# A change to a kernel

A Trainium2 kernel in raw Bass. Each change is traced through the code before it is run; then its result is given, and at the end why.

## The inputs

From the reference program:

~~~python
kernel_name = 'mk_sandwich_d1_jaxref_r8_5a1ea3'
~~~

The reference program's inputs, by name, type and shape:

~~~text
L0_attn_x: float32 [8, 512, 128]
L0_attn_ln_gamma: float32 [128]
L0_attn_ln_beta: float32 [128]
L0_attn_w_qkv: float32 [128, 3072]
L0_attn_w_out: float32 [1024, 128]
L0_ffn_centroids: float32 [8, 128]
L0_ffn_ln_g: float32 [8, 128]
L0_ffn_ln_b: float32 [8, 128]
L0_ffn_w1: float32 [8, 512, 128]
L0_ffn_b1: float32 [8, 512]
L0_ffn_w2: float32 [8, 128, 512]
L0_ffn_b2: float32 [8, 128]
~~~

## The kernel

This version passes the check below. Parts that the changes do not touch are left out, as marked.

~~~python
from contextlib import ExitStack
import numpy as np
import concourse.bass as bass
from concourse import mybir
F32 = mybir.dt.float32
F32R = mybir.dt.float32r
I32 = mybir.dt.int32
U32 = mybir.dt.uint32
ALU = mybir.AluOpType
ACT = mybir.ActivationFunctionType
AX = mybir.AxisListType
B, N, D = 8, 512, 128
H, DH = 16, 64
E, F = 8, 512
P = 128
EPS = 1e-5
SCALE = DH ** -0.5
NP = H // 2
PAIRS = B * NP
KT = N // P
TILES = B * KT
HALF = DH // 2
WC = 2 * P
FC = F // P
LEAD = 3
FIRST_PAIR = -4
# ... lines 27 to 64 stand in the diff
    if n < 0:
        return early.get(n, ())
    return (n + 8,) if n + 8 < PAIRS else ()
def v_made(n):
    return sum(len(v_groups(i)) for i in range(FIRST_PAIR, n))
def clamp(v, top):
    return max(0, min(v, top))
def extra(n):
    b, q = n // NP, n % NP
    if q == 4 and 1 <= b + 2 < B:
        return "x", b + 2
    if q == 0 and 0 <= b - 2 < B:
        return "rank", b - 2
    kind = {3: "o", 6: "xs", 7: "aff"}.get(q)
    return (kind, b - 1) if kind and 0 <= b - 1 < B else None
def max_of(s):
# ... lines 81 to 87 stand in the diff
    with ctx:
        def sem(name):
            return ctx.enter_context(nc.semaphore(name))
        def keep(name, shape, dt=F32):
            return ctx.enter_context(nc.sbuf_tensor(name, shape, dt))
        ident = keep("ident", [P, P])
        ones = keep("ones", [P, P])
        upper = keep("upper", [P, P])
        ones_r = keep("ones_r", [P, P], F32R)
        gbs = keep("gbs", [P, 2])
        minus_half = keep("minus_half", [P, 8])
# ... lines 99 to 118 stand in the diff
        neg_mean = keep("neg_mean", [P, KT])
        var_in = keep("var_in", [P, 2, KT])
        rs = keep("rs", [P, 2, KT])
        nb = keep("nb", [P, 2, KT])
        pst6 = keep("pst6", [P, KT, 6])
        pmv = keep("pmv", [P, KT, 2])
# ... lines 125 to 131 left out
        ra = keep("ra", [P, KT, E])
        rb = keep("rb", [P, KT, E])
        rk = keep("rk", [P, KT + 1, E])
        first = keep("first", [P, KT])
        ohz = keep("ohz", [P, 2 * KT + 1, E])
        oh = ohz[:, KT:2 * KT, :]
        posf = keep("posf", [P, KT])
        pos = keep("pos", [P, KT], U32)
        vals = keep("vals", [P, 2, KT, H * DH])
        late = vals[:, 0, :, :].rearrange("p k n -> p (k n)")
# ... lines 142 to 149 stand in the diff
        wqk_all = at("wqk_all", [P, 2, NP * WC], F32R)
        probs = at("probs", [P, 2, KT, 2, N])
        psums = at("psums", [P, 2, 2, N])
        qk = at("qk", [P, 2, 2, N])
        qk_hi = at("qk_hi", [P, 3, 2, N], F32R)
        qk_lo = at("qk_lo", [P, 2, 2, N], F32R)
        rope_c = at("rope_c", [P, 2, 2, N])
        rope_s = at("rope_s", [P, 2, N])
        rope_w = at("rope_w", [P, 2, N])
        xt = at("xt", [P, N])
        xt_hi = at("xt_hi", [P, 2, N], F32R)
        xt_lo = at("xt_lo", [P, 2, N], F32R)
        xraw = at("xraw", [P, 2, KT, D])
        xn = at("xn", [P, KT, D])
        wv_all = at("wv_all", [P, 2, H * DH], F32R)
        wo_all = at("wo_all", [P, NP, D])
        cs = at("cs", [P, 2, N])
        mxp = at("mxp", [P, 2, KT, P])
        negm = at("negm", [P, 2, N], F32R)
        osb = at("osb", [P, 3, N])
        den_sb = at("den_sb", [P, N])
# ... lines 171 to 173 left out
        rden = at("rden", [P, N])
        onorm = at("onorm", [P, N])
        ot = at("ot", [P, N])
        asb = at("asb", [P, KT, D])
        tm = at("tm", [P, KT, D])
        xq = at("xq", [P, KT, D])
        xst = at("xst", [P, N])
        w_land = probs[:, 0, :, :, :].rearrange("p k h n -> p (k h n)")[:, 0:NP * WC]
# ... lines 182 to 186 left out
        w2s = ff("w2s", [P, E, FC, D])
        rows_in = ff("rows_in", [P, NR, ROW])
        xte = ff("xte", [P, NB, P])
        hcol = ff("hcol", [P, NB, FC, P])
        yrow = ff("yrow", [P, NB, D])
        ores = ff("ores", [P, NB, D])
        fst = ff("fst", [P, NB, 8])
        frs = ff("frs", [P, NB, 2])
        ffn.close()
        bank = [ctx.enter_context(nc.psum_tensor(f"bank{i}", [P, 512], F32)) for i in range(4)]
        st_ps = ctx.enter_context(nc.psum_tensor("st_ps", [P, 2, N], F32))
        mx_ps = ctx.enter_context(nc.psum_tensor("mx_ps", [P, 2, N], F32))
        scr0, scr1, o_ps, out_ps = bank
        h_ps = (mx_ps, st_ps)
        z_ps = o_ps[:, 0:D]
# ... lines 202 to 264 left out
        aff_mm = sem("aff_mm")
        aff_read = sem("aff_read")
        q_mx = sem("q_mx")
        q_ea = sem("q_ea")
        q_oh = sem("q_oh")
# ... lines 270 to 281 stand in the diff
        f_t = sem("f_t")
        f_xte = sem("f_xte")
        f_h = sem("f_h")
        f_r0 = sem("f_r0")
        f_r1 = sem("f_r1")
        f_z = sem("f_z")
# ... lines 288 to 294 stand in the diff
        f_out = [sem(f"f_out{w}") for w in range(NB)]
        def ge(eng, s, v):
            if v is None or isinstance(v, int) and v <= 0:
                return
            eng.wait_ge(s, v)
        def halves(h):
# ... lines 301 to 307 stand in the diff
        x_b = x.rearrange("b (t p) d -> b p t d", p=P)
        out_rows = out.rearrange("b n d -> (b n) d")
        block = ctx.enter_context(nc.Block())
        @block.sync
        def _(sp):
# ... lines 313 to 329 left out
            def rden_in_(m):
                ge(sp, o_norm, m)
                sp.wait_ge(rden_out, 16 * (m + 1))
                for h in range(2):
                    sp.dma_start(rden[halves(h), :], rden_row[h:h + 1, :].to_broadcast([DH, N])).then_inc(rden_in, 16)
# ... lines 335 to 342 left out
            for c in range(4):
                sp.dma_start(w_land[:, c * N:(c + 1) * N], wqk[:, c * N:(c + 1) * N]).then_inc(s_wqk[c], 16)
                if c == 0:
                    sp.dma_start(cs[:, :, :], rope.rearrange("c p n -> p c n")).then_inc(s_const, 16)
            sp.dma_start(wv_land, wv).then_inc(s_wv, 16)
            load_x(1)
# ... lines 349 to 374 stand in the diff
                sp.dma_start(w1st[:, t % NW, :], w1x[bass.ds(e, 1)].rearrange("o p c -> p (o c)")).then_inc(f_w1[t % NW], 16)
            for n in range(FIRST_PAIR, LAST_PAIR):
                b, q = n // NP, n % NP
                m = n - 2
                if q == 1 and 0 <= n and b + 2 < B:
                    load_x(b + 2)
                if q == 2 and 1 <= b <= B:
# ... lines 382 to 392 left out
                if n == 57:
                    sp.wait_ge(av_done, 7 * NP)
                    sp.dma_start(b2s[:, :, :], b2.rearrange("(o e) d -> o e d", o=1).to_broadcast([P, E, D])).then_inc(s_ew, 16)
# ... lines 396 to 401 left out
            for t in range(sum(len(loads_at(n)) for n in range(FIRST_PAIR, LAST_PAIR)), SLOTS):
                load_slot(t)
            for t in range(SLOTS - NB, SLOTS):
                sent(sp, t)
        @block.gpsimd
        def _(pool):
            g = nc.gpsimd
            order = [0]
            def link(ins):
                order[0] += 1
                ins.then_inc(s_gc, 1)
                pool.wait_ge(s_gc, order[0])
            g.memset(ident[:, :], 0.0)
            g.memset(upper[:, :], 1.0)
            g.memset(minus_half[:, :], -0.5)
            g.memset(eps[:, :], EPS)
            link(g.memset(ones[:, :], 1.0))
            g.affine_select(out=ident[:, :], in_=ident[:, :], compare_op=ALU.not_equal, fill=1.0,
                            base=0, pattern=[[-1, P]], channel_multiplier=1).then_inc(s_gconst, 1)
            def rstd_x(b):
                pool.wait_ge(p_v, 2 * KT * (b + 1))
                ge(pool, p_xn, KT * b)
                g.tensor_scalar(pneg[:, :], pmv[:, :, 0], -1.0, None, ALU.mult)
                g.tensor_scalar(pvar[:, :], pmv[:, :, 1], 1.0 + EPS, EPS * EPS, ALU.mult, ALU.add).then_inc(p_g, 1)
                pool.wait_ge(p_g, 2 * b + 1)
                g.tensor_tensor(prs[:, :], pvar[:, :], minus_half[:, 0:KT], ALU.pow).then_inc(p_g, 1)
                pool.wait_ge(p_g, 2 * b + 2)
                g.tensor_tensor(pnb[:, :], pneg[:, :], prs[:, :], ALU.mult).then_inc(p_rstd, 1)
            rstd_x(0)
            g.affine_select(out=upper[:, :], in_=upper[:, :], compare_op=ALU.is_gt, fill=0.0,
                            base=0, pattern=[[1, P]], channel_multiplier=-1)
            def iota(ap, step, cm=0, base_=0):
                return g.iota(ap, [[step, ap.shape[-1]]], base=base_, channel_multiplier=cm,
                              allow_small_or_imprecise_dtypes=True)
            g.memset(pay[:, :, :], 0.0)
            g.memset(fill[:, :], 0.0).then_inc(r_p, 1)
# ... lines 438 to 446 stand in the diff
            iota(part[:, :], 1, cm=1).then_inc(s_gconst, 1)
            def low_x(b):
                pool.wait_ge(p_hi, b + 1)
                g.tensor_tensor(xt_lo[:, b % 2, :], xt[:, :], xt_hi[:, b % 2, :].bitcast(F32), ALU.subtract).then_inc(p_lo, 1)
            def low_weights(c):
                pool.wait_ge(s_whi, c + 1)
                cols = slice(c * N, (c + 1) * N)
                g.tensor_tensor(wqk_all[:, 1, cols], w_land[:, cols], wqk_all[:, 0, cols].bitcast(F32),
                                ALU.subtract).then_inc(s_wlo, 1)
            def low_wv(c):
                pool.wait_ge(s_vhi, c + 1)
                cols = slice(c * N, (c + 1) * N)
                g.tensor_tensor(wv_all[:, 1, cols], wv_land[:, cols], wv_all[:, 0, cols].bitcast(F32),
                                ALU.subtract).then_inc(s_vlo, 1)
# ... lines 461 to 467 left out
            def add_rope(j):
                pool.wait_ge(swap_in, 64 * (j + 1))
                ge(pool, lo_done, j - 1)
                g.tensor_tensor(qk[:, j % 2, :, :], rope_c[:, j % 2, :, :], rope_w[:, :, :], ALU.add).then_inc(rope_added, 1)
            def add_probs(n, half):
                ge(pool, den_mm, n)
                pool.wait_ge(exp_done, 4 * n + 2 * half + 2)
                g.tensor_tensor(psums[:, half, :, :], probs[:, n % 2, 2 * half, :, :], probs[:, n % 2, 2 * half + 1, :, :],
                                ALU.add).then_inc(pool_sum, 1)
            def normalise(m):
# ... lines 478 to 480 left out
                g.tensor_tensor(onorm[:, :], osb[:, m % 3, :], rden[:, :], ALU.mult).then_inc(o_norm, 1)
            def rstd_a(b):
                pool.wait_ge(q_v, 4 * KT * b + 2 * KT)
                g.tensor_scalar(neg_mean[:, :], mv[:, :, 0], -1.0, None, ALU.mult)
                g.tensor_scalar(var_in[:, 0, :], mv[:, :, 1], EPS, None, ALU.add).then_inc(q_g, 1)
                pool.wait_ge(q_g, 4 * b + 1)
                g.tensor_tensor(rs[:, 0, :], var_in[:, 0, :], minus_half[:, 0:KT], ALU.pow).then_inc(q_g, 1)
                pool.wait_ge(q_g, 4 * b + 2)
                g.tensor_tensor(nb[:, 0, :], neg_mean[:, :], rs[:, 0, :], ALU.mult).then_inc(a_rstd, 1)
            def add_x1(b):
# ... lines 491 to 493 left out
                g.tensor_tensor(pay[:, :, X1:X1 + D], xq[:, :, :], tm[:, :, :], ALU.add).then_inc(x1_done, 1)
            def rstd_s(b):
                pool.wait_ge(q_v, 4 * KT * b + 4 * KT)
                both = neg_mean[:, :].rearrange("p (o t) -> p o t", o=1).to_broadcast([P, 2, KT])
                g.tensor_scalar(neg_mean[:, :], mv[:, :, 0], -1.0, None, ALU.mult)
                g.tensor_scalar(var_in[:, 0, :], mv[:, :, 1], EPS, None, ALU.add)
                g.tensor_scalar(var_in[:, 1, :], mv[:, :, 1], 1.0 + EPS, EPS * EPS, ALU.mult, ALU.add).then_inc(q_g, 1)
                pool.wait_ge(q_g, 4 * b + 3)
                g.tensor_tensor(rs[:, :, :], var_in[:, :, :], minus_half[:, :].rearrange("p (o t) -> p o t", o=2), ALU.pow)\
                 .then_inc(q_g, 1)
                pool.wait_ge(q_g, 4 * b + 4)
                g.tensor_tensor(nb[:, :, :], both, rs[:, :, :], ALU.mult).then_inc(x_rstd, 1)
            def scatter(b):
# ... lines 507 to 521 stand in the diff
                    g.tensor_tensor(ores[:, before, :], yrow[:, before, :], rows_in[:, (t - 1) % NR, X1:X1 + D], ALU.add)\
                     .then_inc(f_res, 1)
                    pool.wait_ge(f_res, t)
                    g.indirect_dma_start(out=out_rows,
                                         out_offset=bass.IndirectOffsetOnAxis(
                                             ap=rows_in[:, (t - 1) % NR, TOKEN:TOKEN + 1].bitcast(U32), axis=0),
                                         in_=ores[:, before, :], in_offset=None, bounds_check=B * N - 1,
                                         oob_is_err=False).then_inc(f_out[before], 16)
            for n in range(FIRST_PAIR, LAST_PAIR):
                b, q = n // NP, n % NP
# ... lines 532 to 535 left out
                if q == 3 and 0 <= b and b + 2 < B:
                    rstd_x(b + 2)
                if q == 4 and 0 <= b - 1 < B:
                    rstd_a(b - 1)
                if q == 5 and 0 <= b + 2 < B and b + 2 >= 1:
                    low_x(b + 2)
                if 0 <= n < PAIRS:
                    add_probs(n, 0)
                if q == 1 and 0 <= b - 2 < B:
                    scatter(b - 2)
                if q == 5 and 0 <= b - 1 < B:
                    rstd_s(b - 1)
                if 0 <= n + LEAD < PAIRS:
# ... lines 549 to 560 stand in the diff
                step(t)
        @block.scalar
        def _(act):
            a = nc.scalar
            def high_weights(c):
                act.wait_ge(s_wqk[c], 16)
                cols = slice(c * N, (c + 1) * N)
                a.activation(wqk_all[:, 0, cols], w_land[:, cols], ACT.Copy).then_inc(s_whi, 1)
            def high_wv(c):
                act.wait_ge(s_wv, 16)
                cols = slice(c * N, (c + 1) * N)
                a.activation(wv_all[:, 0, cols], wv_land[:, cols], ACT.Copy).then_inc(s_vhi, 1)
            def norm_x(b):
                act.wait_ge(p_rstd, b + 1)
                ge(act, p_tr, b)
                for t in range(KT):
                    a.activation(xn[:, t, :], xraw[:, b % 2, t, :], ACT.Identity, bias=pnb[:, t:t + 1],
                                 scale=prs[:, t:t + 1]).then_inc(p_xn, 1)
            def turn_x(b):
# ... lines 580 to 583 left out
                a.activation(xt[:, :], scr1[:, :], ACT.Identity, bias=gbs[:, 1:2], scale=gbs[:, 0:1]).then_inc(p_xt, 1)
            def high_x(b):
                act.wait_ge(p_xt, b + 1)
                ge(act, qk_proj, 2 * NP * (b - 1))
                ge(act, v_proj, NP * (b - 1))
                a.activation(xt_hi[:, b % 2, :], xt[:, :], ACT.Copy).then_inc(p_hi, 1)
            def copy_v(G):
                act.wait_ge(v_proj, G + 1)
                b, half, t = G // 8, G % 8 // KT, G % KT
                ge(act, av_done, NP * (b - 1))
                a.activation(vals[:, b % 2, t, half * N:(half + 1) * N], scr0[:, :], ACT.Copy).then_inc(v_read, 1)
# ... lines 595 to 617 left out
            def copy_out(b):
                act.wait_ge(out_mm, NP * (b + 1))
                ge(act, o_tr, b)
                a.activation(ot[:, :], out_ps[:, :], ACT.Copy).then_inc(ot_done, 1)
            def copy_a(b):
                act.wait_ge(o_tr, b + 1)
                a.activation(asb[:, :, :], scr1[:, :].rearrange("p (t d) -> p t d", d=D), ACT.Copy).then_inc(a_copied, 1)
            def norm_a(b):
# ... lines 626 to 628 left out
                for t in range(KT):
                    a.activation(tm[:, t, :], asb[:, t, :], ACT.Identity, bias=nb[:, 0, t:t + 1],
                                 scale=rs[:, 0, t:t + 1]).then_inc(tm_done, 1)
            def norm_s(b):
                act.wait_ge(x_rstd, b + 1)
                for t in range(KT):
                    a.activation(pay[:, t, XS:XS + D], pay[:, t, X1:X1 + D], ACT.Identity, bias=nb[:, 0, t:t + 1],
                                 scale=rs[:, 0, t:t + 1]).then_inc(xs_done, 1)
            def norm_h(b):
                for t in range(KT):
                    a.activation(pay[:, t, XH:XH + D], pay[:, t, X1:X1 + D], ACT.Identity, bias=nb[:, 1, t:t + 1],
# ... lines 640 to 646 left out
                a.activation(ea[:, :], am[:, :], ACT.Exp, scale=-1.0).then_inc(q_ea, 1)
            def step(t):
                if 0 <= t + 2 < SLOTS:
                    u, w = (t + 2) % NB, (t + 2) % NW
                    act.wait_ge(f_t, t + 3)
                    act.wait_ge(f_w1[w], 16 * ((t + 2) // NW + 1))
# ... lines 653 to 664 stand in the diff
            norm_x(0)
            act.wait_ge(s_gconst, 1)
            a.activation(ones_r[:, :], ones[:, :], ACT.Copy).then_inc(s_onesr, 1)
            turn_x(0)
            high_x(0)
            high_wv(0)
# ... lines 671 to 674 left out
            for n in range(FIRST_PAIR, LAST_PAIR):
                b, q = n // NP, n % NP
# ... lines 677 to 679 left out
                if q == 5 and 1 <= b + 2 < B:
# ... lines 681 to 688 left out
                if q == 3 and 0 <= b - 1 < B:
                    copy_out(b - 1)
                if q == 6 and 0 <= b - 1 < B:
                    norm_s(b - 1)
                if q == 0 and 0 <= b - 2 < B:
# ... lines 694 to 700 left out
                if q == 4 and 0 <= b - 1 < B:
                    norm_a(b - 1)
                if q == 6 and 0 <= b - 1 < B:
# ... lines 704 to 706 left out
                if q == 6 and 0 <= b - 1 < B:
                    copy_xs(b - 1)
                if q == 3 and 0 <= b - 1 < B:
                    copy_a(b - 1)
                if q == 4 and 1 <= b + 2 < B:
                    turn_x(b + 2)
                if q == 3 and 0 <= b and b + 2 < B:
# ... lines 714 to 719 left out
        def _(dve):
            v = nc.vector
            steps = [0]
            def link(ins):
                steps[0] += 1
                ins.then_inc(r_v, 1)
                dve.wait_ge(r_v, steps[0])
            def stats_of(tiles_, six, two, own, done):
                for t in range(KT):
                    v.bn_stats(six[:, t, :], tiles_[t]).then_inc(own, 1)
                dve.wait_ge(own, done + KT)
                for t in range(KT):
                    v.bn_aggr(two[:, t, :], six[:, t, :]).then_inc(own, 1)
# ... lines 733 to 740 left out
            def stats_s(b):
                dve.wait_ge(x1_done, b + 1)
                stats_of([pay[:, t, X1:X1 + D] for t in range(KT)], st6, mv, q_v, 4 * KT * b + 2 * KT)
            def rope_products(j, t):
# ... lines 745 to 748 left out
                v.tensor_tensor(rope_s[:, t, :], ps[:, :], cs[:, 1, :], ALU.mult).then_inc(rope_read, 1)
                v.tensor_tensor(rope_c[:, j % 2, t, :], ps[:, :], cs[:, 0, :], ALU.mult).then_inc(rope_read, 1)
            def low_qk(j):
                dve.wait_ge(hi_done, j + 1)
                ge(dve, st_mm, 4 * (j - 1))
                v.tensor_tensor(qk_lo[:, j % 2, :, :], qk[:, j % 2, :, :], qk_hi[:, j % 3, :, :].bitcast(F32),
                                ALU.subtract).then_inc(lo_done, 1)
            def maxima(j, qt):
# ... lines 757 to 759 left out
                v.tensor_reduce(mxp[:, j % 2, qt, 0:P:DH], mx_ps[:, :, :], AX.X, ALU.max).then_inc(max_read, 1)
            def recip(m):
                dve.wait_ge(den8_in, 16 * (m + 1))
                ge(dve, rden_out, 16 * m)
                v.tensor_reduce(dsum[:, :], den8[:, :, :].rearrange("p a c -> p c a"), AX.X, ALU.add).then_inc(den_added, 1)
                dve.wait_ge(den_added, m + 1)
                v.reciprocal(rden8[:, :], dsum[:, :]).then_inc(den_recip, 1)
            def over(ap, n):
                return ap.rearrange("p (e o) -> p e o", o=1).to_broadcast([P, ap.shape[-1], n])
            def under(ap, n):
                return ap.rearrange("p (o e) -> p o e", o=1).to_broadcast([P, n, ap.shape[-1]])
            def choose(b):
# ... lines 772 to 774 left out
                v.tensor_reduce(am[:, :], af[:, :, :], AX.X, ALU.max).then_inc(q_mx, 1)
                dve.wait_ge(q_mx, b + 1)
                link(v.tensor_tensor(ra[:, :, :], af[:, :, :], over(am[:, :], E), ALU.is_lt))
                link(v.scalar_tensor_tensor(out=rb[:, :, :], in0=ra[:, :, :], scalar=float(2 * E),
                                            in1=under(iota8[:, :], KT), op0=ALU.mult, op1=ALU.add))
                link(v.tensor_reduce(first[:, :], rb[:, :, :], AX.X, ALU.min))
                v.tensor_tensor(oh[:, :, :], under(iota8[:, :], KT), over(first[:, :], E), ALU.is_equal).then_inc(q_oh, 1)
# ... lines 782 to 817 stand in the diff
                    link(v.tensor_tensor(a0, a0, a1, ALU.mult))
                    link(v.tensor_tensor(a1, a0, under(iota8[:, :], count), ALU.mult))
# ... lines 820 to 854 stand in the diff
            stats_x(1)
            dve.wait_ge(s_const, 32)
            dve.wait_ge(s_gconst, 2)
            v.tensor_tensor(tri[:, :, :], over(iota8[:, :], E), under(iota8[:, :], E), ALU.is_ge)
            for n in range(FIRST_PAIR, LAST_PAIR):
                b, q = n // NP, n % NP
                for kt in range(KT):
# ... lines 862 to 870 left out
                    if kt == 2 and q == 2 and 0 <= b and b + 2 < B:
                        stats_x(b + 2)
                    if kt == 1 and q == 4 and 0 <= b - 1 < B:
                        stats_a(b - 1)
                    if kt == 1 and q == 5 and 0 <= b - 1 < B:
                        stats_s(b - 1)
                    if kt == 3 and q == 7 and 0 <= b - 1 < B:
                        choose(b - 1)
                    if kt == 3 and q == 0 and 0 <= b - 2 < B:
# ... lines 880 to 887 left out
        def _(pe):
            t_ = nc.tensor
            def extra_read(n):
                last = next((extra(i) for i in range(n - 1, FIRST_PAIR - 1, -1) if extra(i)), None)
                if last:
                    kind, b = last
                    s = {"x": p_xt, "o": a_copied, "xs": xst_done, "aff": aff_read, "rank": rank_read}[kind]
# ... lines 895 to 897 left out
            def turn_x(b):
                pe.wait_ge(p_xn, KT * (b + 1))
                for t in range(KT):
                    ins = t_.transpose(scr1[:, t * P:(t + 1) * P], xn[:, t, :], ident[:, :])
                ins.then_inc(p_tr, 1)
            def project(ps, j, kind):
                b, c0 = j // NP, j % NP * WC + kind * P
                hi, lo = wqk_all[:, 0, c0:c0 + P], wqk_all[:, 1, c0:c0 + P]
                t_.matmul(ps[:, :], lo, xt_hi[:, b % 2, :], start=True, stop=False)
                t_.matmul(ps[:, :], hi, xt_lo[:, b % 2, :], start=False, stop=False)
                t_.matmul(ps[:, :], hi, xt_hi[:, b % 2, :], start=False, stop=True).then_inc(qk_proj, 1)
            def project_q(n):
                j = n + LEAD
                pe.wait_ge(p_lo, j // NP + 1)
                pe.wait_ge(s_wlo, j % NP // 2 + 1)
# ... lines 913 to 921 left out
            def project_v(n, G):
# ... lines 923 to 927 left out
                toks, cols = slice(t * P, (t + 1) * P), slice(half * N, (half + 1) * N)
                t_.matmul(scr0[:, :], xt_hi[:, b % 2, toks], wv_all[:, 1, cols], start=True, stop=False)
                t_.matmul(scr0[:, :], xt_lo[:, b % 2, toks], wv_all[:, 0, cols], start=False, stop=False)
                t_.matmul(scr0[:, :], xt_hi[:, b % 2, toks], wv_all[:, 0, cols], start=False, stop=True).then_inc(v_proj, 1)
            def max_scores(j, qt):
                pe.wait_ge(hi_done, j + 1)
                ge(pe, max_read, 4 * j + qt)
                for h in range(2):
                    ins = t_.matmul(mx_ps[:, h, :], qk_hi[halves(h), j % 3, 0, qt * P:(qt + 1) * P], qk_hi[halves(h), j % 3, 1, :],
                                    start=True, stop=True)
                ins.then_inc(max_mm, 1)
            def turn_max(n):
# ... lines 940 to 945 left out
                for k in range(KT):
                    ins = t_.transpose(scr1[:, k * P:(k + 1) * P], mxp[:, j % 2, k, :], ident[:, :])
                ins.then_inc(t_done, 1)
            def scores(n, kt):
# ... lines 950 to 955 left out
                for h in range(2):
                    t_.matmul(st_ps[:, h, :], lo[halves(h), 1, ks], hi[halves(h), 0, :], start=True, stop=False)
                for h in range(2):
                    t_.matmul(st_ps[:, h, :], hi[halves(h), 1, ks], lo[halves(h), 0, :], start=False, stop=False)
                for h in range(2):
                    t_.matmul(st_ps[:, h, :], hi[halves(h), 1, ks], hi[halves(h), 0, :], start=False, stop=False)
                for h in range(2):
                    ins = t_.matmul(st_ps[:, h, :], ones_r[halves(h), :], negm[halves(h), n % 2, :], start=False, stop=True)
                ins.then_inc(st_mm, 1)
            def weigh(n, kt):
                b, p = n // NP, n % NP
# ... lines 967 to 970 left out
                for h in range(2):
                    c0 = (2 * p + h) * DH
                    ins = t_.matmul(o_ps[halves(h), :], vals[:, b % 2, kt, c0:c0 + DH], probs[:, n % 2, kt, h, :],
                                    start=(kt == 0), stop=(kt == KT - 1))
                if kt == KT - 1:
                    ins.then_inc(av_done, 1)
            def denominators(n):
# ... lines 978 to 982 left out
                for a in range(2):
                    for h in range(2):
                        c0 = (2 * a + h) * HALF
                        ins = t_.matmul(scr1[c0:c0 + HALF, :], ones[:, 0:HALF], psums[:, a, h, :], start=True, stop=True,
                                        tile_position=(0, c0))
                ins.then_inc(den_mm, 1)
            def project_out(m):
                b, p = m // NP, m % NP
# ... lines 991 to 993 left out
                t_.matmul(out_ps[:, :], wo_all[:, p, :], onorm[:, :], start=(p == 0), stop=(p == NP - 1)).then_inc(out_mm, 1)
            def turn_out(b):
                pe.wait_ge(ot_done, b + 1)
                for t in range(KT):
                    ins = t_.transpose(scr1[:, t * P:(t + 1) * P], ot[:, t * P:(t + 1) * P], ident[:, :])
                ins.then_inc(o_tr, 1)
            def turn_xs(b):
                pe.wait_ge(xs_done, KT * (b + 1))
                for t in range(KT):
                    ins = t_.transpose(scr1[:, t * P:(t + 1) * P], pay[:, t, XS:XS + D], ident[:, :])
                ins.then_inc(xs_tr, 1)
            def affinities(b):
                pe.wait_ge(xst_done, b + 1)
                for t in range(KT):
                    ins = t_.matmul(scr1[:, t * E:(t + 1) * E], xst[:, t * P:(t + 1) * P], cts[:, :], start=True, stop=True)
                ins.then_inc(aff_mm, 1)
            def ranks(b):
                pe.wait_ge(q_oh, b + 1)
                flat = ohz[:, :, :].rearrange("p t e -> p (t e)")
                for d in range(KT + 1):
                    ins = t_.matmul(scr1[:, 0:(KT + 1) * E], (ones if d else upper)[:, :], flat[:, (KT - d) * E:(2 * KT + 1 - d) * E],
                                    start=(d == 0), stop=(d == KT))
                ins.then_inc(rank_mm, 1)
            def step(t):
                if 0 <= t + 2 < SLOTS:
                    at_ = (t + 2) % NR
                    pe.wait_ge(f_rows[at_], 16 * ((t + 2) // NR + 1))
# ... lines 1021 to 1023 left out
                    t_.transpose(scr0[:, 0:P], rows_in[:, at_, XH:XH + D], ident[:, :]).then_inc(f_t, 1)
                if 0 <= t + 1 < SLOTS:
                    u, w = (t + 1) % NB, (t + 1) % NW
                    pe.wait_ge(f_xte, t + 2)
                    ge(pe, f_r0, t)
                    ge(pe, f_r1, t)
                    if t + 1 == 0:
                        pe.wait_ge(max_read, KT * PAIRS)
                        pe.wait_ge(exp_done, KT * PAIRS)
                    for c in range(FC):
                        ins = t_.matmul(h_ps[(t + 1) % 2][:, c // 2, c % 2 * P:(c % 2 + 1) * P], w1st[:, w, c * P:(c + 1) * P],
                                        xte[:, u, :], start=True, stop=True)
                    ins.then_inc(f_h, 1)
                if 0 <= t < SLOTS:
                    u = t % NB
                    e = pe.value_load(texp[0:1, t:t + 1], min_val=0, max_val=E - 1)
                    pe.wait_ge(f_r0, t + 1)
                    pe.wait_ge(f_r1, t + 1)
                    ge(pe, f_u, t)
                    if t == 0:
                        pe.wait_ge(o_copied, PAIRS)
                        pe.wait_ge(s_ew, 16 * 9)
                    for c in range(FC):
                        t_.matmul(z_ps, hcol[:, u, c, :], w2s[:, bass.ds(e, 1), c, :].rearrange("p o d -> p (o d)"),
                                  start=(c == 0), stop=False)
                    t_.matmul(z_ps, ident[:, :], b2s[:, bass.ds(e, 1), :].rearrange("p o d -> p (o d)"),
                              start=False, stop=True).then_inc(f_z, 1)
# ... lines 1051 to 1055 left out
            for n in range(FIRST_PAIR, LAST_PAIR):
                for kt in range(KT):
# ... lines 1058 to 1073 left out
                    if kt == 3 and extra(n):
                        kind, b = extra(n)
# ... lines 1076 to 1079 left out
                        if kind == "x":
                            turn_x(b)
                        if kind == "o":
                            turn_out(b)
                        if kind == "xs":
                            turn_xs(b)
                        if kind == "aff":
                            affinities(b)
                        if kind == "rank":
# ... lines 1089 to 1099 left out
def rope_constants():
    inv_freq = (1.0 / 10000.0 ** (np.arange(0, DH, 2, dtype=np.float32) / np.float32(DH))).astype(np.float32)
    at = np.maximum(np.arange(N) - 1, 0).astype(np.float32)
    angle = at[None, :] * inv_freq[:, None]
    cos, sin = np.cos(angle), np.sin(angle)
    tables = np.zeros((2, P, N), np.float32)
# ... lines 1106 to 1108 left out
def kernel(L0_attn_x, L0_attn_ln_gamma, L0_attn_ln_beta, L0_attn_w_qkv, L0_attn_w_out, L0_ffn_centroids,
# ... lines 1110 to 1112 left out
    w = np.asarray(L0_attn_w_qkv).reshape(D, 3, NP, 2, DH)
    parts = (np.asarray(L0_ffn_w1).transpose(0, 2, 1), np.asarray(L0_ffn_b1).reshape(E, FC, P).transpose(0, 2, 1),
             np.asarray(L0_ffn_ln_g).reshape(E, D, 1), np.asarray(L0_ffn_ln_b).reshape(E, D, 1))
    w1x = np.concatenate(parts, axis=2)
    arrays = {
        "x": np.asarray(L0_attn_x),
        "wqk": w[:, 0:2].transpose(0, 2, 1, 3, 4).reshape(D, NP * WC),
        "wv": w[:, 2].reshape(D, H * DH),
        "wo": np.asarray(L0_attn_w_out).reshape(NP, 2 * DH, D).transpose(1, 0, 2).reshape(2 * DH, NP * D),
        "rope": rope_constants(),
        "gb": np.stack([np.asarray(L0_attn_ln_gamma), np.asarray(L0_attn_ln_beta)], axis=1),
# ... lines 1124 to 1130 left out
    args = [nc.dram_tensor(k, a.shape, mybir.dt.from_np(a.dtype), kind="ExternalInput").ap() for k, a in arrays.items()]
# ... lines 1132 to 1134 left out
~~~

## The check

Each version is built for the chip and then run in the instruction-level simulator with its race detector on. The run must end, and the outputs must be finite and agree with the reference within bounds. A version can fail by a data race, a semaphore race, a deadlock, NaN or inf, wrong values, a read of memory that it has not written, or a refusal by the build. The simulator fills memory that was never written with NaN and refuses most reads of bytes that still belong to an earlier tile. The race detector takes semaphore waits and drains, with what follows from them, as order. Queue order serves between TensorE's matmuls and transposes, except in the row-tile case below; on another engine it does not order a compute instruction's write after an earlier compute instruction's read, whatever the distance. It also counts as data races, when nothing orders them, two engines on one PSUM bank and 32-partition quadrant, reads included; two matmuls from different row tiles of one tiling mode into one bank and quadrant; and two Pool instructions in which different Q7 cores both read or both write the same 16 partitions, the cores being counted from each operand's start partition. A wait on an engine's compute instruction covers its earlier compute instructions. Most reads of SBUF or PSUM bytes last written under another tensor's name are refused, padding included.

## Change 1, to the kernel above

~~~diff
--- before.py
+++ after.py
@@ -27,38 +27,31 @@
 LAST_PAIR = PAIRS + 11
 XH, XS, X1, ALPHA, TOKEN, ROW = 0, D, 2 * D, 3 * D, 3 * D + 1, 3 * D + 4
 NO_TOKEN = 1 << 20
-ROUNDS = ((0, B),)
-R_SLOTS = [(b1 - b0) * KT + E - 1 for b0, b1 in ROUNDS]
-R_CAP = [(b1 - b0) * N + P for b0, b1 in ROUNDS]
-R_FIRST = [sum(R_SLOTS[:r]) for r in range(len(ROUNDS))]
-SLOTS = sum(R_SLOTS)
+ROUNDS = ((B, TILES + E - 1),)
+SLOTS = TILES + E - 1
+R_FIRST = [0] + [upto for b1, upto in ROUNDS[:-1]]
+R_COUNT = [upto - first for first, (b1, upto) in zip(R_FIRST, ROUNDS)]
+CAP = B * N + P
+DUMMY = E * CAP
 W1C = F + FC + 2
 NR, NW, NB = 8, 4, 4
-def round_of(b):
-    return next(r for r, (b0, b1) in enumerate(ROUNDS) if b0 <= b < b1)
 def round_of_slot(t):
     return max(r for r in range(len(ROUNDS)) if R_FIRST[r] <= t)
+PER = 2
 def steps_at(n):
     if len(ROUNDS) == 1 or n < PAIRS:
         return range(0)
     top = R_FIRST[-1] - 2
-    return range(-2, 0) if n == PAIRS else range(min(3 * (n - PAIRS - 1), top), min(3 * (n - PAIRS), top))
+    return range(min(PER * (n - PAIRS) - 2, top), min(PER * (n - PAIRS + 1) - 2, top))
 def steps_after():
     done = [t for n in range(PAIRS, LAST_PAIR) for t in steps_at(n)]
     return range(done[-1] + 1 if done else -2, SLOTS + 1)
 def table_at(n, kt):
-    for r, (b0, b1) in enumerate(ROUNDS):
+    for r, (b1, upto) in enumerate(ROUNDS):
         if b1 < B and kt == 3 and b1 * NP + 10 <= n < b1 * NP + 14:
             return r, n - b1 * NP - 10
         if b1 == B and n in (PAIRS + 9, PAIRS + 10) and kt % 2 == 0:
             return r, 2 * (n - PAIRS - 9) + kt // 2
-    return None
-def fills_at(n):
-    for r, (b0, b1) in enumerate(ROUNDS):
-        first = b1 * NP + (11 if b1 < B else 9)
-        each = 2 if b1 < B else 4
-        if first <= n < first + E // each:
-            return r, range(each * (n - first), each * (n - first + 1))
     return None
 def v_groups(n):
     early = {-3: (0, 1), -2: (2, 3, 4), -1: (5, 6, 7)}
@@ -81,7 +74,7 @@
     j, qt = (s + 7) // KT, (s + 7) % KT
     return (j, qt) if 0 <= j < PAIRS else None
 def sandwich_program(nc, x, wqk, wv, wo, rope, gb, cent_t, w1x, w2t, b2, out):
-    rows = [nc.dram_tensor(f"rows{r}", (E * cap + P, ROW), F32, kind="Internal").ap() for r, cap in enumerate(R_CAP)]
+    rows = nc.dram_tensor("rows", (DUMMY + P, ROW), F32, kind="Internal").ap()
     den_row = nc.dram_tensor("den_row", (4, N), F32, kind="Internal").ap()
     rden_row = nc.dram_tensor("rden_row", (2, N), F32, kind="Internal").ap()
     ctx = ExitStack()
@@ -99,20 +92,21 @@
         eps = keep("eps", [P, 1])
         cts = keep("cts", [P, E])
         pay = keep("pay", [P, KT, ROW])
-        base = keep("base", [P, len(ROUNDS), E])
+        base = keep("base", [P, E])
+        taken = keep("taken", [P, E])
+        filled = keep("filled", [P, E], I32)
         token = keep("token", [P, TILES])
         iota8 = keep("iota8", [P, E])
-        first_row = keep("first_row", [P, len(ROUNDS), E])
+        first_row = keep("first_row", [P, E])
         iota128 = keep("iota128", [P, TILES])
-        iotas = keep("iotas", [P, max(R_SLOTS)])
+        iotas = keep("iotas", [P, max(R_COUNT)])
         tri = keep("tri", [P, E, E])
         em = keep("em", [P, E, E])
-        ex = keep("ex", [P, 5, E])
-        sl = keep("sl", [P, 3, max(R_SLOTS)])
+        ex = keep("ex", [P, 8, E])
+        sl = keep("sl", [P, 3, max(R_COUNT)])
         texp = keep("texp", [P, SLOTS], I32)
         tdest = keep("tdest", [P, SLOTS], I32)
         fill = keep("fill", [P, ROW])
-        fpos = keep("fpos", [P, len(ROUNDS), E], U32)
         part = keep("part", [P, 1])
         st6 = keep("st6", [P, KT, 6])
         mv = keep("mv", [P, KT, 2])
@@ -142,8 +136,8 @@
         w1st = late[:, 0:NW * W1C].rearrange("p (w c) -> p w c", c=W1C)
         b2s = late[:, NW * W1C:NW * W1C + E * D].rearrange("p (e d) -> p e d", d=D)
         cmp = late[:, NW * W1C + E * D:NW * W1C + E * D + E * TILES].rearrange("p (e t) -> p e t", t=TILES)
-        sa0 = late[:, 3400:3400 + max(R_SLOTS) * E].rearrange("p (s e) -> p s e", e=E)
-        sa1 = late[:, 3720:3720 + max(R_SLOTS) * E].rearrange("p (s e) -> p s e", e=E)
+        sa0 = late[:, 3400:3400 + max(R_COUNT) * E].rearrange("p (s e) -> p s e", e=E)
+        sa1 = late[:, 3720:3720 + max(R_COUNT) * E].rearrange("p (s e) -> p s e", e=E)
         attn = ExitStack()
         def at(name, shape, dt=F32):
             return attn.enter_context(nc.sbuf_tensor(name, shape, dt))
@@ -270,12 +264,12 @@
         rank_mm = sem("rank_mm")
         rank_read = sem("rank_read")
         q_route = sem("q_route")
-        q_scat = [sem(f"q_scat{r}") for r in range(len(ROUNDS))]
-        s_fpos = sem("s_fpos")
+        q_scat = sem("q_scat")
+        s_filled = sem("s_filled")
         s_route = sem("s_route")
         r_v = sem("r_v")
         r_p = sem("r_p")
-        s_fill = [sem(f"s_fill{r}") for r in range(len(ROUNDS))]
+        s_fill = sem("s_fill")
         s_dummy = sem("s_dummy")
         f_rows = [sem(f"f_rows{w}") for w in range(NR)]
         f_w1 = [sem(f"f_w1{w}") for w in range(NW)]
@@ -288,7 +282,7 @@
         f_u = sem("f_u")
         f_bn = sem("f_bn")
         f_stat = sem("f_stat")
-        f_g = sem("f_g")
+        f_sq = sem("f_sq")
         f_rstd = sem("f_rstd")
         f_norm = sem("f_norm")
         f_res = sem("f_res")
@@ -301,7 +295,7 @@
             return slice(h * DH, (h + 1) * DH)
         def scattered(eng, b):
             if b >= 0:
-                eng.wait_ge(q_scat[round_of(b)], 16 * KT * (b + 1 - ROUNDS[round_of(b)][0]))
+                eng.wait_ge(q_scat, 16 * KT * (b + 1))
         def sent(eng, t):
             if t >= 0:
                 eng.wait_ge(f_out[t % NB], 16 * (t // NB + 1))
@@ -349,26 +343,31 @@
             sp.dma_start(wo_all[:, :, :], wo.rearrange("q (p d) -> q p d", d=D)).then_inc(s_wo, 16)
             sp.dma_start(cts[:, :], cent_t).then_inc(s_cts, 16)
             sp.wait_ge(r_p, 2)
-            for r in range(len(ROUNDS)):
-                sp.dma_start(rows[r][E * R_CAP[r]:E * R_CAP[r] + P, :], fill[:, :]).then_inc(s_dummy, 16)
+            sp.dma_start(rows[DUMMY:DUMMY + P, :], fill[:, :]).then_inc(s_dummy, 16)
             def loads_at(n):
                 if len(ROUNDS) == 1 or n < PAIRS - 1:
                     return range(0)
                 top = R_FIRST[-1]
-                return range(0, 2) if n == PAIRS - 1 else range(min(2 + 3 * (n - PAIRS), top), min(5 + 3 * (n - PAIRS), top))
+                first = 2 + PER * (n - PAIRS)
+                return range(0, 2) if n == PAIRS - 1 else range(min(first, top), min(first + PER, top))
             def load_slot(t):
                 r = round_of_slot(t)
                 if t == R_FIRST[r]:
-                    b0, b1 = ROUNDS[r]
+                    b1, upto = ROUNDS[r]
+                    if b1 == B:
+                        sp.wait_ge(s_filled, 1)
+                        for e in range(E):
+                            end = sp.value_load(filled[0:1, e:e + 1], min_val=0, max_val=DUMMY - P)
+                            sp.dma_start(rows[bass.ds(end, P), :], fill[:, :]).then_inc(s_fill, 16)
+                        sp.wait_ge(s_fill, 16 * E)
                     sp.wait_ge(s_route, r + 1)
-                    sp.wait_ge(q_scat[r], 16 * KT * (b1 - b0))
-                    sp.wait_ge(s_fill[r], 16 * E)
-                    sp.wait_ge(s_dummy, 16 * len(ROUNDS))
+                    sp.wait_ge(q_scat, 16 * KT * b1)
+                    sp.wait_ge(s_dummy, 16)
                     sp.wait_ge(av_done, PAIRS - 1)
                     sp.wait_ge(pool_sum, 2 * (PAIRS - 1))
-                at_row = sp.value_load(tdest[0:1, t:t + 1], min_val=0, max_val=E * R_CAP[r])
+                at_row = sp.value_load(tdest[0:1, t:t + 1], min_val=0, max_val=DUMMY)
                 sent(sp, t - NR)
-                sp.dma_start(rows_in[:, t % NR, :], rows[r][bass.ds(at_row, P), :]).then_inc(f_rows[t % NR], 16)
+                sp.dma_start(rows_in[:, t % NR, :], rows[bass.ds(at_row, P), :]).then_inc(f_rows[t % NR], 16)
                 e = sp.value_load(texp[0:1, t:t + 1], min_val=0, max_val=E - 1)
                 ge(sp, f_r0, t - NW + 1)
                 ge(sp, f_r1, t - NW + 1)
@@ -438,9 +437,9 @@
             pool.wait_ge(r_p, 1)
             g.memset(fill[:, TOKEN:TOKEN + 1].bitcast(U32), NO_TOKEN).then_inc(r_p, 1)
             iota(iota8[:, :], 1)
-            for r, cap in enumerate(R_CAP):
-                iota(first_row[:, r, :], cap)
-                iota(base[:, r, :], cap)
+            g.memset(taken[:, :], 0.0)
+            iota(first_row[:, :], CAP)
+            iota(base[:, :], CAP)
             iota(iota128[:, :], P)
             iota(iotas[:, :], 1)
             iota(token[:, :], P, cm=1)
@@ -507,15 +506,10 @@
                 pool.wait_ge(q_route, b + 1)
                 pool.wait_ge(xh_done, KT * (b + 1))
                 for t in range(KT):
-                    g.indirect_dma_start(out=rows[round_of(b)], out_offset=bass.IndirectOffsetOnAxis(ap=pos[:, t:t + 1], axis=0),
-                                         in_=pay[:, t, :], in_offset=None).then_inc(q_scat[round_of(b)], 16)
+                    g.indirect_dma_start(out=rows, out_offset=bass.IndirectOffsetOnAxis(ap=pos[:, t:t + 1], axis=0),
+                                         in_=pay[:, t, :], in_offset=None).then_inc(q_scat, 16)
             def step(t):
-                w, before = t % NB, (t - 1) % NB
-                if 0 <= t < SLOTS:
-                    pool.wait_ge(f_stat, t + 1)
-                    g.tensor_tensor(frs[:, w, 0:1], fst[:, w, 7:8], eps[:, :], ALU.add).then_inc(f_g, 1)
-                    pool.wait_ge(f_g, t + 1)
-                    g.tensor_tensor(frs[:, w, 0:1], frs[:, w, 0:1], minus_half[:, 0:1], ALU.pow).then_inc(f_rstd, 1)
+                before = (t - 1) % NB
                 if 0 <= t - 1:
                     pool.wait_ge(f_norm, t)
                     sent(pool, t - 1 - NB)
@@ -549,12 +543,6 @@
                     add_rope(n + LEAD)
                 if q == 4 and 0 <= b - 1 < B:
                     add_x1(b - 1)
-                if fills_at(n):
-                    r, experts = fills_at(n)
-                    pool.wait_ge(s_fpos, r + 1)
-                    for e in experts:
-                        g.indirect_dma_start(out=rows[r], out_offset=bass.IndirectOffsetOnAxis(ap=fpos[:, r, e:e + 1], axis=0),
-                                             in_=fill[:, :], in_offset=None).then_inc(s_fill[r], 16)
                 for t in steps_at(n):
                     step(t)
             for t in steps_after():
@@ -653,12 +641,16 @@
                     ge(act, f_h, t + 3 - NB)
                     a.activation(xte[:, u, :], scr0[:, 0:P], ACT.Identity, bias=w1st[:, w, F + FC + 1:F + FC + 2],
                                  scale=w1st[:, w, F + FC:F + FC + 1]).then_inc(f_xte, 1)
+                if 0 <= t - 1:
+                    w = (t - 1) % NB
+                    act.wait_ge(f_stat, t)
+                    a.activation(frs[:, w, 0:1], fst[:, w, 7:8], ACT.Sqrt, bias=eps[:, :]).then_inc(f_sq, 1)
                 if 0 <= t + 1 < SLOTS:
                     u, w = (t + 1) % NB, (t + 1) % NW
                     act.wait_ge(f_h, t + 2)
                     ge(act, f_z, t + 2 - NB)
-                    for c in range(2):
-                        ins = a.activation(hcol[:, u, c, :], h_ps[(t + 1) % 2][:, 0, c * P:(c + 1) * P], ACT.Relu,
+                    for c in range(3):
+                        ins = a.activation(hcol[:, u, c, :], h_ps[(t + 1) % 2][:, c // 2, c % 2 * P:(c % 2 + 1) * P], ACT.Relu,
                                            bias=w1st[:, w, F + c:F + c + 1])
                     ins.then_inc(f_r0, 1)
             high_weights(0)
@@ -782,36 +774,44 @@
             def place(b):
                 dve.wait_ge(q_ea, b + 1)
                 scattered(dve, b - 1)
-                of = base[:, round_of(b), :]
                 link(v.tensor_scalar(posf[:, :], ea[:, :], 1.0, None, ALU.add))
                 link(v.reciprocal(pay[:, :, ALPHA], posf[:, :]))
                 v.tensor_copy(pay[:, :, TOKEN].bitcast(U32), token[:, KT * b:KT * b + KT])
                 dve.wait_ge(rank_mm, b + 1)
                 v.tensor_copy(rk[:, :, :], scr1[:, 0:(KT + 1) * E].rearrange("p (t e) -> p t e", e=E)).then_inc(rank_read, 1)
                 dve.wait_ge(rank_read, b + 1)
-                link(v.tensor_tensor(ra[:, :, :], rk[:, 0:KT, :], under(of, KT), ALU.add))
-                v.tensor_tensor(of, of, rk[:, KT, :], ALU.add)
+                link(v.tensor_tensor(ra[:, :, :], rk[:, 0:KT, :], under(base[:, :], KT), ALU.add))
+                v.tensor_tensor(base[:, :], base[:, :], rk[:, KT, :], ALU.add)
                 link(v.tensor_tensor(rb[:, :, :], ra[:, :, :], oh[:, :, :], ALU.mult))
                 link(v.tensor_reduce(first[:, :], rb[:, :, :], AX.X, ALU.add))
                 v.tensor_copy(pos[:, :], first[:, :]).then_inc(q_route, 1)
             def table(r, part_):
-                b0, b1 = ROUNDS[r]
-                count, dummy, tiles_ = R_SLOTS[r], float(E * R_CAP[r]), KT * (b1 - b0)
+                b1, upto = ROUNDS[r]
+                last, count, tiles_ = b1 == B, R_COUNT[r], KT * b1
                 a0, a1, numbers = sa0[:, 0:count, :], sa1[:, 0:count, :], iotas[:, 0:count]
                 columns = slice(R_FIRST[r], R_FIRST[r] + count)
                 if part_ == 0:
                     dve.wait_ge(q_route, b1)
                     dve.wait_ge(av_done, 7 * NP)
-                    v.tensor_scalar(fpos[:, r, :], base[:, r, :], part[:, 0:1], None, ALU.add).then_inc(s_fpos, 1)
-                    link(v.tensor_tensor(ex[:, 0, :], base[:, r, :], first_row[:, r, :], ALU.subtract))
+                    if last:
+                        v.tensor_copy(filled[:, :], base[:, :]).then_inc(s_filled, 1)
+                    link(v.scalar_tensor_tensor(out=ex[:, 0, :], in0=base[:, :], scalar=0.0 if last else 1.0 - P,
+                                                in1=first_row[:, :], op0=ALU.add, op1=ALU.subtract))
                     link(v.tensor_tensor(cmp[:, :, 0:tiles_], over(ex[:, 0, :], tiles_), under(iota128[:, 0:tiles_], E), ALU.is_gt))
-                    link(v.tensor_reduce(ex[:, 1, :], cmp[:, :, 0:tiles_], AX.X, ALU.add))
+                    link(v.tensor_reduce(ex[:, 5, :], cmp[:, :, 0:tiles_], AX.X, ALU.add))
+                    link(v.tensor_tensor(ex[:, 1, :], ex[:, 5, :], taken[:, :], ALU.subtract))
                 if part_ == 1:
                     link(v.tensor_tensor(em[:, :, :], under(ex[:, 1, :], E), tri[:, :, :], ALU.mult))
                     link(v.tensor_reduce(ex[:, 2, :], em[:, :, :], AX.X, ALU.add))
                     link(v.tensor_tensor(ex[:, 3, :], ex[:, 2, :], ex[:, 1, :], ALU.subtract))
-                    link(v.scalar_tensor_tensor(out=ex[:, 4, :], in0=ex[:, 3, :], scalar=-float(P), in1=first_row[:, r, :],
+                    link(v.tensor_tensor(ex[:, 6, :], taken[:, :], ex[:, 3, :], ALU.subtract))
+                    link(v.scalar_tensor_tensor(out=ex[:, 4, :], in0=ex[:, 6, :], scalar=float(P), in1=first_row[:, :],
                                                 op0=ALU.mult, op1=ALU.add))
+                    if not last:
+                        link(v.scalar_tensor_tensor(out=ex[:, 7, :], in0=ex[:, 2, :], scalar=float(count), in1=taken[:, :],
+                                                    op0=ALU.min, op1=ALU.add))
+                        link(v.tensor_scalar(ex[:, 6, :], ex[:, 3, :], float(count), None, ALU.min))
+                        link(v.tensor_tensor(taken[:, :], ex[:, 7, :], ex[:, 6, :], ALU.subtract))
                 if part_ == 2:
                     link(v.tensor_tensor(a0, under(ex[:, 2, :], count), over(numbers, E), ALU.is_gt))
                     link(v.tensor_tensor(a1, under(ex[:, 3, :], count), over(numbers, E), ALU.is_le))
@@ -820,35 +820,36 @@
                     link(v.tensor_reduce(sl[:, 0, 0:count], a1, AX.X, ALU.add))
                     v.tensor_copy(texp[:, columns], sl[:, 0, 0:count])
                 if part_ == 3:
-                    link(v.tensor_scalar(sl[:, 1, 0:count], numbers, float(P), -dummy, ALU.mult, ALU.add))
+                    link(v.tensor_scalar(sl[:, 1, 0:count], numbers, float(P), -float(DUMMY), ALU.mult, ALU.add))
                     link(v.tensor_tensor(a1, under(ex[:, 4, :], count), over(sl[:, 1, 0:count], E), ALU.add))
                     link(v.tensor_tensor(a1, a0, a1, ALU.mult))
                     link(v.tensor_reduce(sl[:, 2, 0:count], a1, AX.X, ALU.add))
-                    v.tensor_scalar(tdest[:, columns], sl[:, 2, 0:count], dummy, None, ALU.add).then_inc(s_route, 1)
+                    v.tensor_scalar(tdest[:, columns], sl[:, 2, 0:count], float(DUMMY), None, ALU.add).then_inc(s_route, 1)
             def step(t):
-                w, before = t % NB, (t - 1) % NB
+                if 0 <= t - 1:
+                    w = (t - 1) % NB
+                    here = rows_in[:, (t - 1) % NR, :]
+                    dve.wait_ge(f_z, t)
+                    ge(dve, f_res, t - NB)
+                    v.scalar_tensor_tensor(out=yrow[:, w, :], in0=z_ps, scalar=here[:, ALPHA:ALPHA + 1], in1=here[:, XS:XS + D],
+                                           op0=ALU.mult, op1=ALU.add).then_inc(f_u, 1)
+                    dve.wait_ge(f_u, t)
+                    v.bn_stats(fst[:, w, 0:6], yrow[:, w, :]).then_inc(f_bn, 1)
+                    dve.wait_ge(f_bn, t)
+                    v.bn_aggr(fst[:, w, 6:8], fst[:, w, 0:6]).then_inc(f_stat, 1)
                 if 0 <= t + 1 < SLOTS:
                     u = (t + 1) % NB
                     dve.wait_ge(f_h, t + 2)
                     ge(dve, f_z, t + 2 - NB)
-                    for c in range(2, FC):
-                        ins = v.tensor_scalar(hcol[:, u, c, :], h_ps[(t + 1) % 2][:, 1, (c - 2) * P:(c - 1) * P],
-                                              w1st[:, (t + 1) % NW, F + c:F + c + 1], 0.0, ALU.add, ALU.max)
-                    ins.then_inc(f_r1, 1)
+                    v.tensor_scalar(hcol[:, u, 3, :], h_ps[(t + 1) % 2][:, 1, P:2 * P], w1st[:, (t + 1) % NW, F + 3:F + 4], 0.0,
+                                    ALU.add, ALU.max).then_inc(f_r1, 1)
                 if 0 <= t - 1:
+                    w = (t - 1) % NB
+                    dve.wait_ge(f_sq, t)
+                    v.reciprocal(frs[:, w, 1:2], frs[:, w, 0:1]).then_inc(f_rstd, 1)
                     dve.wait_ge(f_rstd, t)
-                    v.tensor_scalar(yrow[:, before, :], yrow[:, before, :], fst[:, before, 6:7], frs[:, before, 0:1],
+                    v.tensor_scalar(yrow[:, w, :], yrow[:, w, :], fst[:, w, 6:7], frs[:, w, 1:2],
                                     ALU.subtract, ALU.mult).then_inc(f_norm, 1)
-                if 0 <= t < SLOTS:
-                    here = rows_in[:, t % NR, :]
-                    dve.wait_ge(f_z, t + 1)
-                    ge(dve, f_res, t + 1 - NB)
-                    v.scalar_tensor_tensor(out=yrow[:, w, :], in0=z_ps, scalar=here[:, ALPHA:ALPHA + 1], in1=here[:, XS:XS + D],
-                                           op0=ALU.mult, op1=ALU.add).then_inc(f_u, 1)
-                    dve.wait_ge(f_u, t + 1)
-                    v.bn_stats(fst[:, w, 0:6], yrow[:, w, :]).then_inc(f_bn, 1)
-                    dve.wait_ge(f_bn, t + 1)
-                    v.bn_aggr(fst[:, w, 6:8], fst[:, w, 0:6]).then_inc(f_stat, 1)
             stats_x(0)
             v.memset(mxp[:, :, :, :], 0.0)
             v.memset(ohz[:, :, :], 0.0)
~~~

### Trace

1. Hunks in order.
   - Constants: `ROUNDS = ((B, TILES + E - 1),)`, `SLOTS`, `R_FIRST`, `R_COUNT`, one `CAP` and `DUMMY`, `PER`; `fills_at` goes.
   - DRAM: a list of `rows` becomes one tensor of `DUMMY + P` rows.
   - SBUF: `base` and `first_row` lose a dimension; `taken` and `filled` (I32) are new; `ex` has 8 planes; `fpos` goes.
   - `sa0`/`sa1` are sized by `R_COUNT`.
   - Semaphores: single `q_scat` and `s_fill`; `s_filled` for `s_fpos`; `f_sq` for `f_g`.
   - SP: one dummy DMA, eight register-addressed fill DMAs in `load_slot`.
   - Pool: memset of `taken`, scatter into `rows`, `step` without the rstd, no fills.
   - ACT `step`: a Sqrt into `frs`; Relu over `range(3)` instead of `range(2)`.
   - DVE: `place`, `table`, and a reordered `step` that handles slot t-1 first, Relu only for chunk 3, then a reciprocal.

2. Constants. TILES = 32, so SLOTS = 39; the old count was 8*4 + 7 = 39. `R_FIRST` = [0], `R_COUNT` = [39]. CAP = 4096 + 128 = 4224, DUMMY = 33792. With one round, `steps_at` and `loads_at` return empty ranges, and `steps_after` gives -2..39. These agree with the old values.

3. Can a fill go out of bounds or over a scattered row? `base` for expert e ends at e*4224 plus its token count, at most 4096. The fill covers 128 rows from there, at most to (e+1)*4224. `max_val=DUMMY - P` = 33664 is exactly 7*4224 + 4096. Scattered positions are below `base`, so the rows are disjoint although `scatter(7)` may still be in flight. The loads come after `sp.wait_ge(s_fill, 16 * E)` and `sp.wait_ge(q_scat, 16 * KT * b1)`, both full totals. Closed.

4. Who writes `filled` before SP's `value_load`? `v.tensor_copy(filled[:, :], base[:, :]).then_inc(s_filled, 1)`, and SP waits on `s_filled`. Is the last update of `base` finished by then? In `place` it is followed by linked DVE instructions whose completion is waited on, and a wait on an engine's compute instruction covers its earlier compute instructions. Closed.

5. `taken` is zeroed on Pool before the `iota(part...)` that increments `s_gconst`; DVE takes `dve.wait_ge(s_gconst, 2)` before its loop. `table` with `last` true: ex0 = base + 0 - first_row, the token count; ex5 counts tiles, ex1 = ex5 - 0; ex6 = -ex3; ex4 = -128*ex3 + first_row. This is the old formula. The `not last` branch is not taken. Texp and tdest values are unchanged.

6. Does the new DVE order deadlock? At step t, DVE first waits `f_z` >= t, given by PE step t-1. PE step t-1 waits `f_u` >= t-1, from the beginning of DVE step t-1, and `f_r1` >= t, from the middle of DVE step t-1 wait: slot t-1's Relu is issued in DVE step t-2, so `f_r1` >= t comes from step t-2. DVE's middle waits `f_h` >= t+2, from PE step t, whose h part needs `f_xte` >= t+2 (ACT step t-1) and `f_r0`, `f_r1` >= t (steps t-2). DVE's end waits `f_sq` >= t, from ACT step t, which needs `f_stat` >= t from the start of the same DVE step. No printed wait closes a cycle. Trip t = -1: no slot t-1, only slot 0's Relu. Last t = 39: DVE takes slot 38 with `f_z` >= 39, given by PE step 38. Lines 1021-1023 are left out and are not judged.

7. Buffers of the new normalisation. `frs[:, w, 0:1]` is written by ACT after `f_stat` >= t, which follows DVE's reciprocal four steps earlier, itself waited on through `f_rstd`. `fst[:, w, 7:8]` is read by ACT and rewritten by DVE four slots later, after `f_sq`. `fst[:, w, 6:7]` and `yrow` are covered by `ge(dve, f_res, t - NB)`, since Pool increments `f_res` only after `f_norm`. The reciprocal's result goes to column 1 and is waited on before use. `eps` is written on Pool ahead of the waited link, and ACT waits `s_gconst` >= 1 before. Sqrt then reciprocal is the route that the Trainium skill advises for rsqrt. Closed.

8. `hcol` writers: chunk 2 moves from DVE to ACT, both behind `f_z` >= t+2-NB, and PE waits on `f_r0` and `f_r1`. SBUF is ordered. What about PSUM on the read side? `h_ps = (mx_ps, st_ps)`, each `[P, 2, N]` F32 with N = 512: index 0 is one 2 KiB bank, index 1 the next. All eight banks are used (4 + 2 + 2), so the two planes are whole banks.

9. Chunk to bank. PE writes chunk c at `[:, c // 2, c % 2 * P:...]`: chunks 0 and 1 in plane 0, chunks 2 and 3 in plane 1. Before, ACT read chunks 0 and 1 (plane 0) and DVE chunks 2 and 3 (plane 1), never one bank. Now ACT's c = 2 reads `h_ps[(t + 1) % 2][:, 1, 0:128]`, and DVE reads `h_ps[(t + 1) % 2][:, 1, P:2 * P]`. Same bank, all 128 partitions, so all four quadrants. The Trainium skill's PSUM page says that a ScalarE read and a VectorE read in one bank and quadrant collide even on disjoint columns; the check counts it as well.

10. Does anything order these two reads? Step t = -1, slot 0: ACT waits `f_h` >= 1, DVE waits `f_h` >= 1, and the `ge` on `f_z` is with 1-NB, skipped. The `f_stat`/`f_sq` parts need t >= 1, so neither engine waits on the other. ACT issues chunks 0, 1, 2; DVE issues chunk 3 at once. Middle trip t = 20, slot 21, plane 1 of `mx_ps`: ACT waits `f_stat` >= 20, which DVE increments before its Relu, so this does not cover the Relu. DVE waits `f_sq` >= 20 only after its Relu, and ACT increments it before its Relus. `f_r0` and `f_r1` are waited on by PE and SP, and their next effect is on later slots. No order in either direction, on any of the 39 slots.

11. Is the collision dependent on timing? The detector takes waits as order, so the missing order suffices: DVE's read and ACT's c = 2 read are concurrent by clocks on every schedule, whether or not ACT's two earlier Relus separate them in time.

12. Weighing. The fills, table, DRAM merge and the Sqrt path close. The split of three Relu chunks to ACT and one to DVE leaves both engines reading plane 1 of the same `h_ps` with no wait between; it is met at the first feed-forward step, slot 0. The forecast is a data race by PSUM bank conflict.

Verdict before the run: it fails with a data race (chance of passing: 4 in 100).

### Result

The version failed with a data race.

~~~text
PsumBankConflict: PSUM bank conflict (core 0): Activation READ(mx_ps) and the earlier DVE READ(mx_ps) both use PSUM bank 7, partitions 0-31, and nothing orders them: the earlier instruction is DVE instruction #1041 and engine Activation is only synchronized with DVE instructions through #1040.
Prior Instruction I-8676 : DVE TensorScalarPtr wait:S[f_h]>=1 out=[dt.float32@hcol_set+384:[[2048, 128], [1, 128]]] in=[dt.float32@mx_ps_set+640:[[1024, 128], [1, 128]], dt.float32@vals_set+515:[[8192, 128], [1, 1]], 0] op0=AluOpType.add reverse0=False op1=AluOpType.max reverse1=False apply_transpose=False is_tensor_scalar_addr=False is_scalar_tensor_tensor=False is_tensor_tensor_scan=False negate_second_output=False  update:S[f_r1]++1
Current Instruction I-6005 : ACT Activation out=[dt.float32@hcol_set+256:[[2048, 128], [1, 128]]] in=[dt.float32@mx_ps_set+512:[[1024, 128], [1, 128]], dt.float32@vals_set+514:[[8192, 128], [1, 1]], 1, 0] func=ActivationFunctionType.Relu  update:S[f_r0]++1
~~~

## Trying a fix

Steps 9 and 10 found this: `Current Instruction I-6005` is ACT's chunk 2 (`mx_ps_set+512`), `Prior Instruction I-8676` is DVE's chunk 3 (`+640`). Both read `PSUM bank 7`, unordered. A repair must give each reader its own bank; packing chunks 0 to 2 into plane 0 keeps the new split.

~~~diff
--- before.py
+++ after.py
@@ -651,5 +651,5 @@
                     ge(act, f_z, t + 2 - NB)
                     for c in range(3):
-                        ins = a.activation(hcol[:, u, c, :], h_ps[(t + 1) % 2][:, c // 2, c % 2 * P:(c % 2 + 1) * P], ACT.Relu,
+                        ins = a.activation(hcol[:, u, c, :], h_ps[(t + 1) % 2][:, 0, c * P:(c + 1) * P], ACT.Relu,
                                            bias=w1st[:, w, F + c:F + c + 1])
                     ins.then_inc(f_r0, 1)
@@ -842,5 +842,5 @@
                     dve.wait_ge(f_h, t + 2)
                     ge(dve, f_z, t + 2 - NB)
-                    v.tensor_scalar(hcol[:, u, 3, :], h_ps[(t + 1) % 2][:, 1, P:2 * P], w1st[:, (t + 1) % NW, F + 3:F + 4], 0.0,
+                    v.tensor_scalar(hcol[:, u, 3, :], h_ps[(t + 1) % 2][:, 1, 0:P], w1st[:, (t + 1) % NW, F + 3:F + 4], 0.0,
                                     ALU.add, ALU.max).then_inc(f_r1, 1)
                 if 0 <= t - 1:
@@ -1033,5 +1033,5 @@
                         pe.wait_ge(exp_done, KT * PAIRS)
                     for c in range(FC):
-                        ins = t_.matmul(h_ps[(t + 1) % 2][:, c // 2, c % 2 * P:(c % 2 + 1) * P], w1st[:, w, c * P:(c + 1) * P],
+                        ins = t_.matmul(h_ps[(t + 1) % 2][:, c // 3, c % 3 * P:(c % 3 + 1) * P], w1st[:, w, c * P:(c + 1) * P],
                                         xte[:, u, :], start=True, stop=True)
                     ins.then_inc(f_h, 1)
~~~

ACT now reads columns 0 to 383 of plane 0 and DVE columns 0 to 127 of plane 1, for both `mx_ps` and `st_ps`. Three chunks fit the 512 columns, and each matmul is a complete group, so sharing a bank loses no sum. Every wait stays: PE reuses a buffer after `f_r0` and `f_r1`. The failed run stopped at slot 0, so a later fault in the new normalisation order could still show, but its waits close. Chance of passing: 91 in 100.

The patched version passed the check.

The pass confirms that the two readers no longer share a bank and that no second fault lay behind the first in the check; the patched version was not run on a chip. The patch cures the fault by placement, adds no wait and keeps both the three-to-one split and the overlap of the readers. Giving chunk 2 back to VectorE would also mend it, at the price of that split. The try's sentence that a repair must give each reader its own bank is too strict: a wait that orders the two reads of the one bank would also remove the conflict.

## Why change 1 failed

The rule that decides the case is in the check's terms and on the Trainium skill's PSUM page: two different engines on one bank and quadrant conflict unless a wait or a drain orders them, read against read and disjoint columns included.

Before the change the split followed the planes: ScalarE read chunks 0 and 1 from plane 0, VectorE chunks 2 and 3 from plane 1.

A chip can be harmed: the skill page measures `PSUM_COLLISION` and wrong data for such overlapping reads. Whether these two overlap in time is not run; ScalarE does two Relus first.

The trace in hindsight. Steps 8 to 10 decided it. Two slips in step 10 leave the finding intact. "slot 21, plane 1 of `mx_ps`" is false: `h_ps[21 % 2]` is `h_ps[1]`, which is `st_ps`. "their next effect is on later slots" is false too: `f_r0` and `f_r1` first release the z matmuls of the same slot, in TensorE's next step. The pass of the patched version supports the closings of steps 3 to 7 under the simulator. Step 6 set lines 1021-1023 aside unjudged. One sentence of step 7 is false without effect on the finding: for rsqrt the Trainium skill's ScalarE page advises VectorE's reciprocal followed by a Sqrt, while this code takes the Sqrt first and the reciprocal after it.

To carry over. When work on a PSUM tile is redivided between engines, recompute which bank and quadrants each engine's chunk falls in; disjoint columns of one bank still conflict, even for two reads, where the engines share a quadrant and nothing orders them.
